# A change to a kernel

A Trainium2 kernel in raw Bass. Each change is traced through the code before it is run; then its result is given, and at the end why.

## The inputs

From the reference program:

~~~python
kernel_name = 'mk_adaln_d1_jaxref_r8_0735a8'
_drawn_inputs = setup_inputs
def setup_inputs(seed: int=0):
    np.random.seed(seed)
    _w = jnp.asarray
    def _L0_attn_setup():
        import jax, jax.numpy as jnp
        import numpy as np
        B, T, D = (4, 512, 128)
        def _ssm(v, A, C):
            decay = jax.nn.sigmoid(A)
            vT = jnp.swapaxes(v, 0, 1)
            def step(h, vt):
                h = decay * h + vt
                return (h, h)
            h0 = jnp.zeros(vT.shape[1:], dtype=v.dtype)
            _, hs = jax.lax.scan(step, h0, vT)
            return jnp.swapaxes(hs, 0, 1) * C
        key = jax.random.key(seed)
        ks = jax.random.split(key, 7)
        s_in = 1.0 / np.sqrt(D)
        return {'x': jax.random.normal(ks[0], (B, T, D), dtype=jnp.float32), 'W_in': jax.random.uniform(ks[1], (D, 2 * D), jnp.float32, -s_in, s_in), 'b_in': jax.random.uniform(ks[2], (2 * D,), jnp.float32, -s_in, s_in), 'A': jax.random.normal(ks[3], (D,), dtype=jnp.float32), 'C': jax.random.normal(ks[4], (D,), dtype=jnp.float32), 'W_out': jax.random.uniform(ks[5], (D, D), jnp.float32, -s_in, s_in), 'b_out': jax.random.uniform(ks[6], (D,), jnp.float32, -s_in, s_in)}
    _L0_attn_in = _L0_attn_setup()
    def _L0_ffn_setup():
        import jax, jax.numpy as jnp
        import numpy as np
        THRESHOLD = 0.1
        key = jax.random.key(seed)
        k1, k2, k3 = jax.random.split(key, 3)
        B, S, D, E = (4, 512, 128, 8)
        inputs = jax.random.normal(k1, (B, S, D), dtype=jnp.float32)
        gate_w = jax.random.normal(k2, (D, E), dtype=jnp.float32) * 0.02
        gate_b = jnp.zeros((E,), dtype=jnp.float32)
        expert_w = jax.random.normal(k3, (E, D, D), dtype=jnp.float32) * 0.02
        expert_b = jnp.zeros((E, D), dtype=jnp.float32)
        return {'inputs': inputs, 'gate_w': gate_w, 'gate_b': gate_b, 'expert_w': expert_w, 'expert_b': expert_b}
    _L0_ffn_in = _L0_ffn_setup()
    _L0_c = _w((lambda *s: np.random.randn(*s).astype(np.float32) * 0.05)(8, 128))
    _L0_wmod = _w((lambda *s: np.random.randn(*s).astype(np.float32) * 0.05)(128, 6 * 128) * 128 ** (-0.5))
    _d = {'L0_attn_x': _L0_attn_in['x'], 'L0_attn_W_in': _L0_attn_in['W_in'], 'L0_attn_b_in': _L0_attn_in['b_in'], 'L0_attn_A': _L0_attn_in['A'], 'L0_attn_C': _L0_attn_in['C'], 'L0_attn_W_out': _L0_attn_in['W_out'], 'L0_attn_b_out': _L0_attn_in['b_out'], 'L0_ffn_gate_w': _L0_ffn_in['gate_w'], 'L0_ffn_gate_b': _L0_ffn_in['gate_b'], 'L0_ffn_expert_w': _L0_ffn_in['expert_w'], 'L0_ffn_expert_b': _L0_ffn_in['expert_b'], 'L0_c': _L0_c, 'L0_wmod': _L0_wmod}
    _x0 = _d['L0_attn_x']
    _d['L0_attn_x'] = jax.random.normal(jax.random.fold_in(jax.random.key(seed), 1), (8, 1024, 128), dtype=_x0.dtype)
    del _x0
    return _d
def setup_inputs(seed=0):
    import zlib
    import numpy as np
    out = dict(_drawn_inputs(seed))
    spreads = {'L0_ffn_gate_b': (0.0, 0.8), 'L0_ffn_expert_b': (0.0, 0.777)}
    factors = {'L0_attn_b_in': 3.692, 'L0_attn_b_out': 4.289, 'L0_ffn_gate_w': 4.616}
    for name, (base, spread) in spreads.items():
        noise = np.random.default_rng([zlib.crc32(name.encode()), seed]).standard_normal(out[name].shape)
        drawn = base * np.exp(spread * noise) if base else spread * noise
        out[name] = jnp.asarray(drawn.astype(out[name].dtype))
    for name, factor in factors.items():
        out[name] = (out[name] * factor).astype(out[name].dtype)
    return out
~~~

## The kernel

This version passes the check below. Parts that the changes do not touch are left out, as marked.

~~~python
# ... lines 1 to 10 stand in the diff
P = 128
TILES = 4
GROUP = TILES * P
# ... lines 14 to 20 stand in the diff
DVE_HALF = 7
PART = 32
def adaln_kernel(nc, x_d, w_in_d, b_in_d, a_d, c_skip_d, w_out_d, b_out_d, gate_w_d, gate_b_d,
                 expert_w_d, expert_b_d, cond_d, wmod_d, out_d):
    batches, seq, d = x_d.shape
    experts = gate_w_d.shape[1]
    groups = batches * seq // GROUP
    per_batch = seq // GROUP
    assert d == P and experts == 8 and per_batch == 2 and groups % SLOTS == 0
    TE = TILES * experts
    first_looped, looped = 1, groups - SLOTS
    x_g = x_d.rearrange("b t d -> (b t) d").rearrange("(g j p) d -> g p j d", j=TILES, p=P)
    out_g = out_d.rearrange("b t d -> (b t) d").rearrange("(g j p) d -> g p j d", j=TILES, p=P)
    with ExitStack() as ctx:
        def sb(name, shape, dt=F32):
            return ctx.enter_context(nc.sbuf_tensor(name, shape, dt))
        def bank(name):
            return ctx.enter_context(nc.psum_tensor(name, [P, 512], F32))
        def sem(name):
            return ctx.enter_context(nc.semaphore(name))
        ident = sb("ident", [P, P])
        w_in = sb("w_in", [P, 2 * P])
        wmod = sb("wmod", [P, 6 * P])
        w_out = sb("w_out", [P, P])
# ... lines 45 to 51 stand in the diff
        expert_b = sb("expert_b", [3 * TE, TILES * P])
        expert_b_parts = sb("expert_b_parts", [3 * TE, TILES * P], F32R)
        cond = sb("cond", [batches, P])
        cond_tanh = sb("cond_tanh", [batches, P])
# ... lines 56 to 63 left out
        decay = sb("decay", [P, 1])
# ... lines 65 to 71 left out
        b_v_parts = sb("b_v_parts", [3 * PART, P], BF16)
        ones_bf = sb("ones_bf", [3 * PART, GROUP], BF16)
        gab_parts = sb("gab_parts", [3 * PART, P], BF16)
        pick_bf = sb("pick_bf", [3 * PART, batches, P], BF16)
# ... lines 76 to 80 left out
        x_in = sb("x_in", [P, SLOTS, GROUP])
        x1 = sb("x1", [P, SLOTS, GROUP])
        xn1 = sb("xn1", [P, 2, GROUP])
        xn2 = sb("xn2", [P, 2, GROUP])
        h1_t = sb("h1_t", [P, 2, GROUP])
        h2_t = sb("h2_t", [P, 2, GROUP])
        h2_hi = sb("h2_hi", [P, 2, GROUP], F32R)
        h2_lo = sb("h2_lo", [P, 2, GROUP], F32R)
        hs = sb("hs", [P, 2, GROUP])
        gate_th = sb("gate_th", [P, 2, GROUP])
# ... lines 91 to 104 stand in the diff
        l_sum = sb("l_sum", [P, TILES])
        keep = sb("keep", [P, TILES, experts])
        w_sum = sb("w_sum", [P, TILES])
        w_inv = sb("w_inv", [P, TILES])
        w_kept = sb("w_kept", [P, TILES, experts])
        wts = sb("wts", [P, 2, TILES, experts])
        w_parts = sb("w_parts", [P, 3, TE], F32R)
        w_parts_t = sb("w_parts_t", [3 * TE, 2, P], F32R)
        z = sb("z", [P, 2, TILES, experts, P])
        mix = sb("mix", [P, 2, TILES, P])
        mix_g = sb("mix_g", [P, 2, TILES, P])
        ring = [bank(f"ring{r}") for r in range(RING)]
        bank_a = bank("bank_a")
        bank_b = bank("bank_b")
        bank_v = bank("bank_v")
# ... lines 120 to 122 left out
        late_in = sem("late_in")
# ... lines 124 to 130 left out
        hi_ready = sem("hi_ready")
        gb_ready = sem("gb_ready")
        picks_ready = sem("picks_ready")
        silu2_ready = sem("silu2_ready")
# ... lines 135 to 140 stand in the diff
        silu_t_done = sem("silu_t_done")
        mod_done = sem("mod_done")
        ga_done = sem("ga_done")
# ... lines 144 to 150 stand in the diff
        xn1_ready = sem("xn1_ready")
        xn2_ready = sem("xn2_ready")
        xt_ready = sem("xt_ready")
        h1_ready = sem("h1_ready")
        v_ready = sem("v_ready")
        g_ready = sem("g_ready")
        scan_done = sem("scan_done")
        gate_done = sem("gate_done")
        y_ready = sem("y_ready")
        o_ready = sem("o_ready")
        x1_ready = sem("x1_ready")
        x1t_ready = sem("x1t_ready")
# ... lines 163 to 173 stand in the diff
        bias_ready = sem("bias_ready")
# ... lines 175 to 181 stand in the diff
        out_ready = sem("out_ready")
        out_sent = sem("out_sent")
        x1_free = sem("x1_free")
        block = ctx.enter_context(nc.Block())
        def steps(eng, step, first, last):
            for s in range(first, first_looped):
                step(s, 0)
            with eng.Fori(0, looped // SLOTS) as i:
                for s in range(first_looped, first_looped + SLOTS):
                    step(s, i)
            for s in range(first_looped + looped, last + 1):
                step(s, 0)
        def wait_apart(eng, *waits):
            waits = [(semaphore, v if isinstance(v, int) else eng.to_reg(v)) for semaphore, v in waits]
            eng.wait_ge(ident_ready, 1)
            for semaphore, value in waits:
                eng.wait_ge(semaphore, value)
# ... lines 199 to 202 left out
        def slot_of(buf, g):
            if isinstance(g, int):
                return by_tile(buf[:, g % SLOTS, :])
            return buf[:, bass.ds(g % SLOTS, 1), :].rearrange("p s (j n) -> p (s j) n", j=TILES)
        @block.sync
        def _(sp):
            def arrived(g):
                sp.wait_ge(x_loaded, 16 * (g + 1))
                sp.sem_inc(x_ready, 1)
# ... lines 212 to 220 stand in the diff
                sp.wait_ge(out_sent, 16 * (g + 1))
                sp.sem_inc(x1_free, 1)
            load(0)
            sp.sem_inc(x1_free, SLOTS)
            sp.dma_start(cond[:, :], cond_d).then_inc(cond_in, 16)
            sp.dma_start(wmod[:, :], wmod_d).then_inc(cond_in, 16)
            sp.dma_start(w_in[:, :], w_in_d).then_inc(early_in, 16)
# ... lines 228 to 241 stand in the diff
        @block.gpsimd
        def _(pool):
            nc.gpsimd.memset(ident[:, :], 0.0).then_inc(ident_zero, 1)
            nc.gpsimd.memset(expert_b[:, :], 0.0).then_inc(zeroed, 1)
            pool.wait_ge(ident_zero, 1)
            nc.gpsimd.affine_select(out=ident[:, :], in_=ident[:, :], compare_op=ALU.not_equal,
                                    fill=1.0, base=0, pattern=[[-1, P]],
# ... lines 249 to 262 stand in the diff
                    pool.wait_ge(e_used[k % RING], 2 * g + k // RING + 1 + 2 * q)
                nc.gpsimd.tensor_tensor(z[:, g % 2, t, 0:4, :], z[:, g % 2, t, 0:4, :],
                                        z[:, g % 2, t, 4:8, :], ALU.add).then_inc(pair_added, 1)
            def step(s, i):
                q = SLOTS * i
                g1, g0, gt = s + 1, s, s - 1
                E, T = 0 <= g0 < groups, 0 <= gt < groups
                if g1 >= 2:
                    if g1 < groups:
                        wait_apart(pool, (rstd_ready, g1 + 3 + q), (x1t_ready, g1 - 1 + q))
                else:
                    pool.wait_ge(rstd_ready, g1 + 3)
                if 0 <= g1 < groups:
                    norm(x1, g1 % SLOTS, xn2, g1, 0).then_inc(xn2_ready, 1)
                if 0 <= g1 + 2 < groups:
                    if g1 >= 0:
                        wait_apart(pool, (xt_ready, g1 + 1 + q))
                    norm(x_in, (g1 + 2) % SLOTS, xn1, g1, TILES).then_inc(xn1_ready, 1)
                if E:
                    fold(g0, 0, q)
                    fold(g0, 1, q)
                if T:
                    wait_apart(pool, (mix_ready, gt + 1 + q))
                    if gt == 0:
                        pool.wait_ge(gb_ready, 1)
                    b = gt // per_batch + (SLOTS // per_batch) * i
                    nc.gpsimd.tensor_tensor(
                        mix_g[:, gt % 2], mix[:, gt % 2],
                        gb_all[:, bass.ds(b, 1), :].to_broadcast([P, TILES, P]),
                        ALU.mult).then_inc(mixg_ready, 1)
                if E:
                    pool.wait_ge(pair_added, 4 * g0 + 2 + 4 * q)
                    nc.gpsimd.tensor_tensor(z[:, g0 % 2, 0:2, 0:2, :], z[:, g0 % 2, 0:2, 0:2, :],
                                            z[:, g0 % 2, 0:2, 2:4, :], ALU.add).then_inc(pair_added, 1)
                    fold(g0, 2, q)
                if s == -3:
                    pool.wait_ge(hi_ready, 1)
                    nc.gpsimd.tensor_tensor(expert_w_lo[:, :], expert_w[:, :],
                                            expert_w_hi[:, :].bitcast(F32),
                                            ALU.subtract).then_inc(lo_ready, 1)
            steps(pool, step, -3, groups)
        @block.scalar
        def _(act):
            def column(v):
                return v.rearrange("(p o) -> p o", o=1)
            def row(v):
                return v.rearrange("(o n) -> o n", o=1)
            act.dma_start(a_col[:, :], column(a_d)).then_inc(early_in, 16)
            act.dma_start(b_gate[:, :], column(b_in_d[P:2 * P])).then_inc(early_in, 16)
            act.dma_start(c_col[:, :], column(c_skip_d)).then_inc(early_in, 16)
            act.dma_start(b_v_row[:, :], row(b_in_d[0:P])).then_inc(early_in, 16)
# ... lines 314 to 320 stand in the diff
                    expert_w_d[4 * h:4 * h + 4].rearrange("e d n -> d e n")).then_inc(late_in, 16)
            act.wait_ge(cond_in, 32)
            act.wait_ge(early_in, 16 * 6)
            nc.scalar.activation(cond_tanh[:, :], cond[:, :], ACT.Tanh, scale=0.5)
# ... lines 325 to 330 left out
            for part in range(3):
                for t in range(TILES):
                    r = part * TE + t * experts
                    act.dma_start(expert_b[r:r + experts, t * P:(t + 1) * P], expert_b_d).then_inc(bias_in, 16)
            def late_prep():
                act.wait_ge(late_in, 16 * 5)
# ... lines 337 to 340 left out
                for h in range(2):
                    last = nc.scalar.copy(gb_all[:, 4 * h:4 * h + 4, :],
                                          ring[2 + h][:, :].rearrange("p (b n) -> p b n", b=4))
                last.then_inc(gb_ready, 1)
            def mod(k, b):
                return mod_cols[:, k, bass.ds(b, 1)]
            def weigh(g0, k, q):
                r, t, h = k % RING, k // 2, k % 2
                act.wait_ge(e_ready[r], 2 * g0 + k // RING + 1 + 2 * q)
                for e in range(4 * h, 4 * h + 4):
                    last = nc.scalar.activation(
                        z[:, g0 % 2, t, e, :], ring[r][:, (e % 4) * P:(e % 4 + 1) * P], ACT.Copy,
                        scale=wts[:, g0 % 2, t, e:e + 1])
                last.then_inc(e_used[r], 1)
            def step(s, i):
                q = SLOTS * i
                g2, g1, g0, gt = s + 2, s + 1, s, s - 1
                bq = (SLOTS // per_batch) * i
                A, B, E, T = 0 <= g2 < groups, 0 <= g1 < groups, 0 <= g0 < groups, 0 <= gt < groups
                if s == -2:
                    late_prep()
                if T:
                    weigh(gt, 6, q)
                if A:
# ... lines 365 to 367 left out
                    nc.scalar.activation(gate_th[:, g2 % 2, :], bank_g[:, :], ACT.Tanh,
                                         bias=b_gate_half[:, 0:1], scale=0.5).then_inc(gate_done, 1)
# ... lines 370 to 374 left out
                if B:
                    if g1 >= 2:
                        wait_apart(act, (x1t_ready, g1 + 1 + q), (h2_split, g1 - 1 + q),
                                   (e_ready[RING - 1], 2 * g1 - 2 + 2 * q))
                    else:
                        act.wait_ge(x1t_ready, g1 + 1)
                    b = g1 // per_batch + bq
                    nc.scalar.activation(h2_t[:, g1 % 2, :], bank_b[:, :], ACT.Identity,
                                         bias=mod(2, b), scale=mod(3, b))
                    nc.scalar.activation(h2_hi[:, g1 % 2, :], bank_b[:, :], ACT.Identity,
# ... lines 385 to 389 left out
                if 0 <= g2 + 1 < groups:
# ... lines 391 to 396 left out
                    b = (g2 + 1) // per_batch + bq
                    nc.scalar.activation(h1_t[:, (g2 + 1) % 2, :], bank_a[:, :], ACT.Identity,
                                         bias=mod(0, b), scale=mod(1, b)).then_inc(h1_ready, 1)
                if E:
                    act.wait_ge(wt_ready, g0 + 1 + q)
                    nc.scalar.copy(w_parts_t[:, g0 % 2, :], bank_g[0:3 * TE, 0:P]).then_inc(wt_copied, 1)
                if B:
                    act.wait_ge(sub_ready, g1 + 1 + q)
                    nc.scalar.activation(l_exp[:, :, :], l_sub[:, :, :], ACT.Exp).then_inc(exp_ready, 1)
            steps(act, step, -3, groups)
        @block.vector
        def _(dve):
            vec = nc.vector
            made = [0]
            def prep(ins):
                made[0] += 1
                ins.then_inc(prep_step, 1)
                dve.wait_ge(prep_step, made[0])
            def split_rows(src, rest, mid, dst, n):
                prep(vec.tensor_copy(dst[0:n, :], src))
                prep(vec.tensor_tensor(rest, src, dst[0:n, :], ALU.subtract))
                prep(vec.tensor_copy(dst[PART:PART + n, :], rest))
                prep(vec.tensor_copy(mid, dst[PART:PART + n, :]))
                prep(vec.tensor_tensor(rest, rest, mid, ALU.subtract))
                return vec.tensor_copy(dst[2 * PART:2 * PART + n, :], rest)
            def picks():
                one_hot = ident[0:batches, 0:batches].unsqueeze(2).to_broadcast([batches, batches, P])
# ... lines 424 to 426 left out
                for part in range(3):
                    last = vec.tensor_copy(pick_bf[PART * part:PART * part + batches, :, :], one_hot)
                last.then_inc(picks_ready, 1)
            def modulation():
                dve.wait_ge(mod_done, 1)
                for k, plus in ((0, 0.0), (1, 1.0), (2, 0.0), (3, 1.0)):
                    last = vec.tensor_scalar(mod_cols[:, k, :], bank_b[:, k * batches:(k + 1) * batches],
                                             plus, None, ALU.add)
                last.then_inc(mod_ready, 1)
                dve.wait_ge(mod_done, 2)
                rows = bank_v[0:batches, 0:2 * P]
                prep(vec.tensor_scalar(g_sign[:, :], rows, 0.0, 2.0, ALU.is_ge, ALU.mult))
                prep(vec.tensor_scalar(g_sign[:, :], g_sign[:, :], -1.0, None, ALU.add))
                prep(vec.tensor_tensor(g_abs[:, :], g_sign[:, :], rows, ALU.mult))
                vec.scalar_tensor_tensor(out=g_rows[:, :], in0=g_abs[:, :], scalar=GATE_FLOOR,
                                         in1=g_sign[:, :], op0=ALU.max, op1=ALU.mult).then_inc(guarded, 1)
            def v_bias():
                prep(vec.tensor_scalar(decay[:, :], a_tanh[:, :], 0.5, 0.5, ALU.mult, ALU.add))
                split_rows(b_v_row[:, :], res_row[:, :], res_row_mid[:, :], b_v_parts, 1) \
# ... lines 446 to 451 stand in the diff
                    vec.tensor_tensor(w_outg[:, 4 * h:4 * h + 4, :],
                                      ring[h][:, :].rearrange("p (b n) -> p b n", b=4),
                                      w_outc[:, :].unsqueeze(1).to_broadcast([P, 4, P]), ALU.mult)
                prep(vec.tensor_tensor(res_rows[:, :], g_rows[:, 0:P], b_out_row[:, :], ALU.mult))
                split_rows(res_rows[:, :], res_rows[:, :], res_rows_mid[:, :], gab_parts, batches) \
                    .then_inc(outw_ready, 1)
            def bias_parts():
                dve.wait_ge(hi_ready, 2)
                low = slice(2 * TE, 3 * TE)
                vec.tensor_tensor(expert_b_parts[low, :], expert_b[low, :],
                                  expert_b_parts[low, :].bitcast(F32), ALU.subtract) \
# ... lines 463 to 469 stand in the diff
                    dve.wait_ge(root_step, ROOT * (pair + 2) + n + ROOT * q)
# ... lines 471 to 588 stand in the diff
                    bias_parts()
                if A:
                    dve.wait_ge(o_ready, g2 + 1 + q)
                    dve.wait_ge(x1_free, g2 + 1 + q)
                    vec.tensor_tensor(x1[:, g2 % SLOTS, :], bank_a[:, :], x_in[:, g2 % SLOTS, :],
                                      ALU.add).then_inc(x1_ready, 1)
# ... lines 595 to 608 stand in the diff
                        root(n, g2, q)
                    if n == 0 and T:
                        dve.wait_ge(pair_added, 4 * gt + 4 + 4 * q)
                        dve.wait_ge(e_used[3], 2 * gt + 2 + 2 * q)
# ... lines 613 to 655 stand in the diff
        @block.tensor
        def _(pe):
            mm = nc.tensor.matmul
            pe.wait_ge(ident_ready, 1)
# ... lines 660 to 664 left out
            for k, section in enumerate((0, 1, 3, 4)):
                last = mm(bank_b[:, k * batches:(k + 1) * batches],
                          wmod[:, section * P:(section + 1) * P], silu_t[:, :], start=True, stop=True)
            last.then_inc(mod_done, 1)
            for k, section in enumerate((2, 5)):
                last = mm(bank_v[0:batches, k * P:(k + 1) * P], silu_t[:, :],
                          wmod[:, section * P:(section + 1) * P], start=True, stop=True)
            last.then_inc(mod_done, 1)
            def gate_rows():
                pe.wait_ge(picks_ready, 1)
                pe.wait_ge(guarded, 1)
                for k, done in ((0, ga_done), (1, gb_done)):
                    for b in range(batches):
                        last = mm(ring[2 * k + b // 4][:, (b % 4) * P:(b % 4 + 1) * P], pick[:, b, :],
                                  g_rows[:, k * P:(k + 1) * P], start=True, stop=True)
                    last.then_inc(done, 1)
            def turn(bank_x, src, par, done):
                for j in range(TILES):
                    last = nc.tensor.transpose(bank_x[:, j * P:(j + 1) * P], tile(src, par, j), ident[:, :])
                last.then_inc(done, 1)
            def half(k, g0, q):
                r, t, h = k % RING, k // 2, k % 2
                if g0 >= 1 or k >= RING:
                    pe.wait_ge(e_used[r], 2 * g0 + k // RING + 2 * q)
                cols = slice(4 * h * P, (4 * h + 4) * P)
                hi, lo = tile(h2_hi, g0 % 2, t), tile(h2_lo, g0 % 2, t)
                mm(ring[r][:, :], hi, expert_w_hi[:, cols], start=True, stop=False)
                mm(ring[r][:, :], hi, expert_w_lo[:, cols], start=False, stop=False)
                mm(ring[r][:, :], lo, expert_w_hi[:, cols], start=False, stop=True).then_inc(e_ready[r], 1)
            def step(s, i):
                q = SLOTS * i
                g2, g1, g0, gt = s + 2, s + 1, s, s - 1
                bq = (SLOTS // per_batch) * i
                A, B, E, T = 0 <= g2 < groups, 0 <= g1 < groups, 0 <= g0 < groups, 0 <= gt < groups
# ... lines 699 to 706 left out
                if A:
# ... lines 708 to 711 left out
                    elif not E:
                        pe.wait_ge(scan_done, g2)
                    mm(bank_v[:, :], b_v_parts[:, :], ones_bf[:, :], start=True, stop=False)
                    mm(bank_v[:, :], w_in[:, 0:P], h1_t[:, g2 % 2, :], start=False,
                       stop=True).then_inc(v_ready, 1)
                    if g0 >= 1:
                        pe.wait_ge(wt_copied, g0 + q)
                    mm(bank_g[:, :], w_in[:, P:2 * P], h1_t[:, g2 % 2, :], start=True,
# ... lines 720 to 724 left out
                if T:
                    pe.wait_ge(wt_copied, gt + 1 + q)
                    if gt == 0:
                        pe.wait_ge(bias_parts_ready, 1)
                    if A:
                        pe.wait_ge(scan_done, g2 + 1 + q)
                    else:
                        pe.wait_ge(mix_ready, gt)
                    mm(bank_v[:, :], w_parts_t[:, gt % 2, :], expert_b_parts[:, :], start=True,
                       stop=True).then_inc(bias_ready, 1)
                if A:
# ... lines 736 to 738 left out
                    b = g2 // per_batch + bq
                    mm(bank_a[:, :], pick_bf[:, bass.ds(b, 1), :].rearrange("p b n -> p (b n)"),
                       gab_parts[:, :].unsqueeze(1).to_broadcast([3 * PART, TILES, P]),
                       start=True, stop=False)
                    for j in range(TILES):
                        last = mm(bank_a[:, j * P:(j + 1) * P], tile(y_t, g2 % 2, j),
                                  w_outg[:, bass.ds(b, 1), :].rearrange("p b n -> p (b n)"),
                                  start=False, stop=(j == TILES - 1))
                    last.then_inc(o_ready, 1)
# ... lines 748 to 763 stand in the diff
                    if g2 >= 0:
                        pe.wait_ge(x1_ready, g2 + 1 + q)
                    turn(bank_a, xn1, (g2 + 1) % 2, xt_ready)
                if E:
                    half(5, g0, q)
                    pe.wait_ge(wp_ready, g0 + 1 + q)
                    pe.wait_ge(gate_done, min(g2 + 1, groups) + q)
                    nc.tensor.transpose(bank_g[0:3 * TE, 0:P],
# ... lines 772 to 775 left out
            steps(pe, step, -3, groups)
# ... lines 777 to 797 left out
~~~

## The check

Each version is built for the chip and then run in the instruction-level simulator with its race detector on. The run must end, and the outputs must be finite and agree with the reference within bounds. A version can fail by a data race, a semaphore race, a deadlock, NaN or inf, wrong values, a read of memory that it has not written, or a refusal by the build. The simulator fills memory that was never written with NaN and refuses most reads of bytes that still belong to an earlier tile.

## Change 1, to the kernel above

~~~diff
--- before.py
+++ after.py
@@ -1,10 +1,10 @@
 from contextlib import ExitStack
 import concourse.bass as bass
 from concourse import mybir
+I32 = mybir.dt.int32
 F32 = mybir.dt.float32
 F32R = mybir.dt.float32r
 BF16 = mybir.dt.bfloat16
-I32 = mybir.dt.int32
 ALU = mybir.AluOpType
 ACT = mybir.ActivationFunctionType
 AX = mybir.AxisListType
@@ -14,7 +14,9 @@
 LN_EPS = 1e-5
 THRESHOLD = 0.1
 GATE_FLOOR = 0.25
-RSQRT_SEED = float(0x5F3759DF)
+RSQRT_SEED = float(0x5F1FFFF9)
+RSQRT_C, RSQRT_D = 0.703952253, 2.38924456
+LAST_SCALE = 0.375
 SLOTS = 4
 RING = 4
 HALVES = 8
@@ -45,7 +47,10 @@
         w_outc = sb("w_outc", [P, P])
         w_outg = sb("w_outg", [P, batches, P])
         gate_w = sb("gate_w", [P, experts])
-        gate_b = sb("gate_b", [P, experts])
+        gate_b = sb("gate_b", [1, TE])
+        gate_b_rest = sb("gate_b_rest", [1, TE])
+        gate_b_mid = sb("gate_b_mid", [1, TE])
+        gate_b_parts = sb("gate_b_parts", [3 * PART, TE], BF16)
         expert_w = sb("expert_w", [P, experts * P])
         expert_w_hi = sb("expert_w_hi", [P, experts * P], F32R)
         expert_w_lo = sb("expert_w_lo", [P, experts * P], F32R)
@@ -91,14 +96,12 @@
         y_t = sb("y_t", [P, 2, GROUP])
         bn1 = sb("bn1", [P, TILES, 6])
         bn2 = sb("bn2", [P, TILES, 6])
-        mean_var = sb("mean_var", [P, 2 * TILES, 2])
+        mean_var = sb("mean_var", [P, 2, 2 * TILES, 2])
         var_e = sb("var_e", [P, 2 * TILES])
         half_bits = sb("half_bits", [P, 2 * TILES], I32)
         guess = sb("guess", [P, 2 * TILES])
         guess_t = sb("guess_t", [P, 2 * TILES])
         rstd = sb("rstd", [P, 2, 2 * TILES])
-        neg_mean = sb("neg_mean", [P, 2, 2 * TILES])
-        logit = sb("logit", [P, TILES, experts])
         l_max = sb("l_max", [P, TILES])
         l_sub = sb("l_sub", [P, TILES, experts])
         l_exp = sb("l_exp", [P, TILES, experts])
@@ -135,6 +138,7 @@
         mod_ready = sem("mod_ready")
         guarded = sem("guarded")
         v_bias_ready = sem("v_bias_ready")
+        gate_b_ready = sem("gate_b_ready")
         outw_ready = sem("outw_ready")
         bias_parts_ready = sem("bias_parts_ready")
         prep_step = sem("prep_step")
@@ -144,7 +148,8 @@
         gb_done = sem("gb_done")
         x_loaded = sem("x_loaded")
         x_ready = sem("x_ready")
-        bn_done = sem("bn_done")
+        bn1_done = sem("bn1_done")
+        bn2_done = sem("bn2_done")
         stats_done = sem("stats_done")
         root_step = sem("root_step")
         rstd_ready = sem("rstd_ready")
@@ -163,11 +168,11 @@
         h2_ready = sem("h2_ready")
         h2_split = sem("h2_split")
         logit_ready = sem("logit_ready")
-        logit_read = sem("logit_read")
         router_step = sem("router_step")
         sub_ready = sem("sub_ready")
         exp_ready = sem("exp_ready")
         w_ready = sem("w_ready")
+        hi_part_ready = sem("hi_part_ready")
         wp_ready = sem("wp_ready")
         wt_ready = sem("wt_ready")
         wt_copied = sem("wt_copied")
@@ -175,7 +180,6 @@
         e_ready = [sem(f"e_ready{r}") for r in range(RING)]
         e_used = [sem(f"e_used{r}") for r in range(RING)]
         pair_added = sem("pair_added")
-        chain_step = sem("chain_step")
         mix_step = sem("mix_step")
         mix_ready = sem("mix_ready")
         mixg_ready = sem("mixg_ready")
@@ -212,9 +216,9 @@
             def load(g):
                 sp.dma_start(slot_of(x_in, g), x_g[g]).then_inc(x_loaded, 16)
             def refill(g):
-                arrived(g + SLOTS - 1)
                 wait_apart(sp, (x1_ready, g + 1))
                 sp.dma_start(slot_of(x_in, g), x_g[g + SLOTS]).then_inc(x_loaded, 16)
+                arrived(g + SLOTS)
             def store(g):
                 wait_apart(sp, (out_ready, g + 1))
                 sp.dma_start(out_g[g], slot_of(x1, g)).then_inc(out_sent, 16)
@@ -228,14 +232,14 @@
             for g in range(1, SLOTS):
                 arrived(g - 1)
                 load(g)
+            arrived(SLOTS - 1)
             head = 3
             for g in range(head):
                 refill(g)
             with sp.Fori(0, groups - SLOTS - head) as g:
                 store(g)
                 refill(g + head)
-            arrived(groups - 1)
-            sp.sem_inc(x_ready, 1)
+            sp.sem_inc(x_ready, 2)
             with sp.Fori(groups - SLOTS - head, groups) as g:
                 store(g)
             sp.wait_ge(out_sent, 16 * groups)
@@ -249,14 +253,15 @@
                                     channel_multiplier=1).then_inc(ident_ready, 1)
             nc.gpsimd.memset(b_v_parts[:, :], 0.0)
             nc.gpsimd.memset(gab_parts[:, :], 0.0)
+            nc.gpsimd.memset(gate_b_parts[:, :], 0.0)
             nc.gpsimd.memset(ones_bf[:, :], 1.0)
             nc.gpsimd.memset(pick_bf[:, :, :], 0.0).then_inc(zeroed, 1)
             def norm(src, slot_src, dst, pair, col):
                 for j in range(TILES):
                     last = nc.gpsimd.tensor_scalar(
                         tile(dst, pair % 2, j), tile(src, slot_src, j),
-                        neg_mean[:, pair % 2, col + j:col + j + 1],
-                        rstd[:, pair % 2, col + j:col + j + 1], ALU.add, ALU.mult)
+                        mean_var[:, pair % 2, col + j, 0:1],
+                        rstd[:, pair % 2, col + j:col + j + 1], ALU.subtract, ALU.mult)
                 return last
             def fold(g, t, q):
                 for k in (2 * t, 2 * t + 1):
@@ -314,7 +319,8 @@
             act.dma_start(b_out_row[:, :], row(b_out_d).to_broadcast([batches, P])).then_inc(early_in, 16)
             act.dma_start(w_out[:, :], w_out_d).then_inc(late_in, 16)
             act.dma_start(gate_w[:, :], gate_w_d).then_inc(late_in, 16)
-            act.dma_start(gate_b[:, :], row(gate_b_d).to_broadcast([P, experts])).then_inc(late_in, 16)
+            act.dma_start(gate_b[:, :].rearrange("o (j e) -> o j e", j=TILES),
+                          row(gate_b_d).unsqueeze(1).to_broadcast([1, TILES, experts])).then_inc(late_in, 16)
             for h in range(2):
                 act.dma_start(
                     expert_w[:, h * 512:(h + 1) * 512].rearrange("p (e n) -> p e n", e=4),
@@ -446,6 +452,8 @@
                     .then_inc(v_bias_ready, 1)
             def out_weights():
                 dve.wait_ge(late_in, 16 * 5)
+                split_rows(gate_b[:, :], gate_b_rest[:, :], gate_b_mid[:, :], gate_b_parts, 1) \
+                    .then_inc(gate_b_ready, 1)
                 prep(vec.tensor_scalar(w_outc[:, :], w_out[:, :], c_half[:, 0:1], None, ALU.mult))
                 dve.wait_ge(ga_done, 1)
                 for h in range(2):
@@ -463,7 +471,7 @@
                     .then_inc(bias_parts_ready, 1)
             def stats(buf, g, bn, j):
                 return vec.bn_stats(bn[:, j, :], tile(buf, g % SLOTS, j))
-            ROOT = 11
+            ROOT = 9
             def root(n, pair, q):
                 par = pair % 2
                 if n:
@@ -471,118 +479,119 @@
                 else:
                     dve.wait_ge(stats_done, pair + 3 + q)
                 if n == 0:
-                    vec.tensor_scalar(neg_mean[:, par, :], mean_var[:, :, 0], -1.0, None, ALU.mult)
-                    ins = vec.tensor_scalar(var_e[:, :], mean_var[:, :, 1], LN_EPS, None, ALU.add)
+                    ins = vec.tensor_scalar(var_e[:, :], mean_var[:, par, :, 1], LN_EPS, None, ALU.add)
                 elif n == 1:
                     ins = vec.tensor_scalar(half_bits[:, :], var_e[:, :].bitcast(I32), 1, None,
                                             ALU.logical_shift_right)
                 elif n == 2:
                     ins = vec.tensor_scalar(guess[:, :].bitcast(I32), half_bits[:, :], -1.0, RSQRT_SEED,
                                             ALU.mult, ALU.add)
-                elif n % 3 == 0:
-                    ins = vec.scalar_tensor_tensor(out=guess_t[:, :], in0=guess[:, :], scalar=-0.5,
-                                                   in1=guess[:, :], op0=ALU.mult, op1=ALU.mult)
-                elif n % 3 == 1:
+                elif n == 3:
+                    ins = vec.scalar_tensor_tensor(out=guess_t[:, :], in0=guess[:, :],
+                                                   scalar=-LAST_SCALE * RSQRT_C, in1=guess[:, :],
+                                                   op0=ALU.mult, op1=ALU.mult)
+                elif n == 5:
+                    ins = vec.scalar_tensor_tensor(out=guess[:, :], in0=guess_t[:, :],
+                                                   scalar=LAST_SCALE * RSQRT_C * RSQRT_D, in1=guess[:, :],
+                                                   op0=ALU.add, op1=ALU.mult)
+                elif n == 6:
+                    ins = vec.scalar_tensor_tensor(out=guess_t[:, :], in0=guess[:, :],
+                                                   scalar=LAST_SCALE ** -2, in1=guess[:, :],
+                                                   op0=ALU.mult, op1=ALU.mult)
+                elif n in (4, 7):
                     ins = vec.tensor_tensor(guess_t[:, :], guess_t[:, :], var_e[:, :], ALU.mult)
+                elif n == 8:
+                    ins = vec.scalar_tensor_tensor(out=guess_t[:, :], in0=guess_t[:, :], scalar=-10.0 / 3.0,
+                                                   in1=guess_t[:, :], op0=ALU.add, op1=ALU.mult)
                 else:
-                    dst = rstd[:, par, :] if n == ROOT else guess[:, :]
-                    ins = vec.scalar_tensor_tensor(out=dst, in0=guess_t[:, :], scalar=1.5,
+                    ins = vec.scalar_tensor_tensor(out=rstd[:, par, :], in0=guess_t[:, :], scalar=5.0,
                                                    in1=guess[:, :], op0=ALU.add, op1=ALU.mult)
                 ins.then_inc(rstd_ready if n == ROOT else root_step, 1)
-            ROUTER, ROUTER_ALL = 7, 11
+            ROUTER, ROUTER_ALL = 6, 10
             def router(n, g, q):
                 def before(k):
                     dve.wait_ge(router_step, ROUTER * g + k + ROUTER * q)
                 spread = [P, TILES, experts]
+                logit = bank_b[:, 0:TE].rearrange("p (j e) -> p j e", j=TILES)
                 if n == 0:
                     dve.wait_ge(logit_ready, g + 1 + q)
-                    vec.tensor_tensor(logit[:, :, :],
-                                      bank_b[:, 0:TE].rearrange("p (j e) -> p j e", j=TILES),
-                                      gate_b[:, :].unsqueeze(1).to_broadcast(spread),
-                                      ALU.add).then_inc(logit_read, 1)
+                    vec.tensor_reduce(l_max[:, :], logit, AX.X, ALU.max).then_inc(router_step, 1)
                 elif n == 1:
-                    dve.wait_ge(logit_read, g + 1 + q)
-                    vec.tensor_reduce(l_max[:, :], logit[:, :, :], AX.X, ALU.max).then_inc(router_step, 1)
-                elif n == 2:
                     before(1)
-                    vec.tensor_tensor(l_sub[:, :, :], logit[:, :, :],
+                    vec.tensor_tensor(l_sub[:, :, :], logit,
                                       l_max[:, :].unsqueeze(2).to_broadcast(spread),
                                       ALU.subtract).then_inc(sub_ready, 1)
-                elif n == 3:
+                elif n == 2:
                     dve.wait_ge(exp_ready, g + 1 + q)
                     vec.tensor_reduce(l_sum[:, :], l_exp[:, :, :], AX.X, ALU.add).then_inc(router_step, 1)
-                elif n == 4:
+                elif n == 3:
                     before(2)
                     vec.scalar_tensor_tensor(out=keep[:, :, :], in0=l_sum[:, :].unsqueeze(2).to_broadcast(spread),
                                              scalar=THRESHOLD, in1=l_exp[:, :, :],
                                              op0=ALU.mult, op1=ALU.is_le).then_inc(router_step, 1)
-                elif n == 5:
+                elif n == 4:
                     before(3)
                     vec.tensor_tensor(w_kept[:, :, :], keep[:, :, :], l_exp[:, :, :],
                                       ALU.mult).then_inc(router_step, 1)
-                elif n == 6:
+                elif n == 5:
                     before(4)
                     vec.tensor_reduce(w_sum[:, :], w_kept[:, :, :], AX.X, ALU.add).then_inc(router_step, 1)
-                elif n == 7:
+                elif n == 6:
                     before(5)
                     vec.reciprocal(w_inv[:, :], w_sum[:, :]).then_inc(router_step, 1)
-                elif n == 8:
+                elif n == 7:
                     before(6)
                     if g >= 2:
                         dve.wait_ge(e_used[2], 2 * g - 2 + 2 * q)
                     vec.tensor_tensor(wts[:, g % 2], w_kept[:, :, :],
                                       w_inv[:, :].unsqueeze(2).to_broadcast(spread),
                                       ALU.mult).then_inc(w_ready, 1)
-                elif n == 9:
+                elif n == 8:
                     dve.wait_ge(w_ready, g + 1 + q)
                     if g >= 1:
                         dve.wait_ge(wt_ready, g + q)
                     vec.tensor_copy(w_parts[:, 0:3:2, :],
                                     wts[:, g % 2].rearrange("p j e -> p (j e)").unsqueeze(1)
-                                    .to_broadcast([P, 2, TE])).then_inc(router_step, 1)
+                                    .to_broadcast([P, 2, TE])).then_inc(hi_part_ready, 1)
                 else:
-                    before(7)
+                    dve.wait_ge(hi_part_ready, g + 1 + q)
                     vec.tensor_tensor(w_parts[:, 1, :], wts[:, g % 2].rearrange("p j e -> p (j e)"),
                                       w_parts[:, 0, :].bitcast(F32), ALU.subtract).then_inc(wp_ready, 1)
-            def chain(n, g, q):
+            def weigh_last(n, g, q):
                 if n == 0:
                     dve.wait_ge(e_ready[3], 2 * g + 2 + 2 * q)
                     dve.wait_ge(e_used[2], 2 * g + 2 + 2 * q)
-                else:
-                    dve.wait_ge(chain_step, 3 * g + n + 3 * q)
                 ins = vec.scalar_tensor_tensor(
-                    out=z[:, g % 2, 3, 0, :], in0=ring[3][:, n * P:(n + 1) * P],
-                    scalar=wts[:, g % 2, 3, 4 + n:5 + n], in1=z[:, g % 2, 3, 0, :],
+                    out=z[:, g % 2, 3, n, :], in0=ring[3][:, n * P:(n + 1) * P],
+                    scalar=wts[:, g % 2, 3, 4 + n:5 + n], in1=z[:, g % 2, 3, n, :],
                     op0=ALU.mult, op1=ALU.add)
-                ins.then_inc(e_used[3] if n == 3 else chain_step, 1)
+                if n == 3:
+                    ins.then_inc(e_used[3], 1)
             def step(s, i):
                 q = SLOTS * i
                 g2, g1, gt = s + 2, s + 1, s - 1
                 A, B, T = 0 <= g2 < groups, 0 <= g1 < groups, 0 <= gt < groups
                 next_norm = 0 <= g2 + 2 < groups
-                if T:
-                    chain(0, gt, q)
+                more_x = 0 <= g2 + 3 < groups
+                def x_stats(j):
+                    if more_x:
+                        if j == 0:
+                            dve.wait_ge(x_ready, g2 + 4 + q)
+                        ins = stats(x_in, g2 + 3, bn1, j)
+                        if j == TILES - 1:
+                            ins.then_inc(bn1_done, 1)
                 if A:
+                    dve.wait_ge(gate_done, g2 + 1 + q)
                     dve.wait_ge(scan_done, g2 + 1 + q)
-                    dve.wait_ge(gate_done, g2 + 1 + q)
                     vec.scalar_tensor_tensor(out=y_t[:, g2 % 2, :], in0=gate_th[:, g2 % 2, :], scalar=1.0,
                                              in1=hs[:, g2 % 2, :], op0=ALU.add,
                                              op1=ALU.mult).then_inc(y_ready, 1)
                 if T:
-                    chain(1, gt, q)
+                    for n in range(4):
+                        weigh_last(n, gt, q)
                     dve.wait_ge(pair_added, 4 * gt + 3 + 4 * q)
                     vec.tensor_tensor(mix[:, gt % 2, 0:2, :], z[:, gt % 2, 0:2, 0, :],
                                       z[:, gt % 2, 0:2, 1, :], ALU.add)
-                    chain(2, gt, q)
-                if next_norm:
-                    dve.wait_ge(x_ready, g2 + 3 + q)
-                    for j in range(2):
-                        last = stats(x_in, g2 + 2, bn1, j)
-                if T:
-                    chain(3, gt, q)
-                if next_norm:
-                    for j in range(2, TILES):
-                        last = stats(x_in, g2 + 2, bn1, j)
                 if g2 == 0:
                     out_weights()
                 if g1 == 0:
@@ -595,14 +604,17 @@
                     dve.wait_ge(x1_ready, g2 + 1 + q)
                     for j in range(TILES):
                         last = stats(x1, g2, bn2, j)
+                    last.then_inc(bn2_done, 1)
                 if A or next_norm:
-                    last.then_inc(bn_done, 1)
-                    wait_apart(dve, (bn_done, g2 + 3 + q))
+                    if A:
+                        wait_apart(dve, (bn2_done, g2 + 1 + q))
+                    else:
+                        dve.wait_ge(bn1_done, g2 + 3)
                     for j in range(TILES):
                         if A:
-                            last = vec.bn_aggr(mean_var[:, j, :], bn2[:, j, :])
+                            last = vec.bn_aggr(mean_var[:, g2 % 2, j, :], bn2[:, j, :])
                         if next_norm:
-                            last = vec.bn_aggr(mean_var[:, TILES + j, :], bn1[:, j, :])
+                            last = vec.bn_aggr(mean_var[:, g2 % 2, TILES + j, :], bn1[:, j, :])
                     last.then_inc(stats_done, 1)
                 for n in range(ROOT + 1):
                     if A or next_norm:
@@ -613,43 +625,50 @@
                         vec.tensor_reduce(mix[:, gt % 2, 2:4, :],
                                           z[:, gt % 2, 2:4, 0:4, :].rearrange("p t e n -> p t n e"),
                                           AX.X, ALU.add).then_inc(mix_step, 1)
-                    if n == 1 and T:
+                    if n == 1:
+                        x_stats(0)
+                    if n == 2 and T:
                         dve.wait_ge(bias_ready, gt + 1 + q)
                         dve.wait_ge(mix_step, gt + 1 + q)
                         vec.tensor_tensor(mix[:, gt % 2], mix[:, gt % 2], by_tile(bank_v[:, :]),
                                           ALU.add).then_inc(mix_ready, 1)
-                    if n == 2 and B:
+                    if n == 3:
+                        x_stats(1)
+                    if n == 4 and B:
                         dve.wait_ge(h2_ready, g1 + 1 + q)
                         vec.tensor_tensor(h2_lo[:, g1 % 2, :], h2_t[:, g1 % 2, :],
                                           h2_hi[:, g1 % 2, :].bitcast(F32),
                                           ALU.subtract).then_inc(h2_split, 1)
-                    if 3 <= n < 6 and B:
-                        router(n - 3, g1, q)
-                    if n == 6 and 0 <= g2 + 1 < groups:
-                        if g2 + 1 == 0:
-                            v_bias()
-                        dve.wait_ge(v_ready, g2 + 2 + q)
-                        if (g2 + 1) % per_batch:
-                            dve.wait_ge(scan_done, g2 + 1 + q)
-                        vec.tensor_tensor_scan(
-                            hs[:, (g2 + 1) % 2, :], decay[:, 0:1].to_broadcast([P, GROUP]), bank_v[:, :],
-                            hs[:, g2 % 2, GROUP - 1:GROUP] if (g2 + 1) % per_batch else 0.0,
-                            ALU.mult, ALU.add).then_inc(scan_done, 1)
-                    if n >= 7 and B:
-                        router(n - 4, g1, q)
-                    if n == 9 and T:
+                    if n == 5:
+                        x_stats(2)
+                    if n >= 6 and n < 8 and B:
+                        router(n - 6, g1, q)
+                    if n == 8:
+                        x_stats(3)
+                if 0 <= g2 + 1 < groups:
+                    if g2 + 1 == 0:
+                        v_bias()
+                    dve.wait_ge(v_ready, g2 + 2 + q)
+                    if (g2 + 1) % per_batch:
+                        dve.wait_ge(scan_done, g2 + 1 + q)
+                    vec.tensor_tensor_scan(
+                        hs[:, (g2 + 1) % 2, :], decay[:, 0:1].to_broadcast([P, GROUP]), bank_v[:, :],
+                        hs[:, g2 % 2, GROUP - 1:GROUP] if (g2 + 1) % per_batch else 0.0,
+                        ALU.mult, ALU.add).then_inc(scan_done, 1)
+                for n in range(2, ROUTER_ALL):
+                    if B:
+                        router(n, g1, q)
+                    if n == 3 and T:
                         dve.wait_ge(mixg_ready, gt + 1 + q)
                         vec.tensor_tensor(x1[:, gt % SLOTS, :],
                                           mix_g[:, gt % 2].rearrange("p j n -> p (j n)"),
                                           x1[:, gt % SLOTS, :], ALU.add).then_inc(out_ready, 1)
-                if B:
-                    for n in range(ROOT - 3, ROUTER_ALL):
-                        router(n, g1, q)
-            vec.memset(mean_var[:, :, :], 1.0)
+            vec.memset(mean_var[:, :, :, :], 1.0)
             picks()
             dve.wait_ge(tanh_ready, 1)
             vec.scalar_tensor_tensor(out=cond_silu2[:, :], in0=cond_tanh[:, :], scalar=1.0,
                                      in1=cond[:, :], op0=ALU.add, op1=ALU.mult).then_inc(silu2_ready, 1)
+            step(-5, 0)
             step(-4, 0)
             modulation()
             steps(dve, step, -3, groups)
@@ -748,16 +767,19 @@
                 if B:
                     pe.wait_ge(xn2_ready, g1 + 1 + q)
                     if g1 >= 1:
-                        pe.wait_ge(logit_read, g1 + q)
+                        pe.wait_ge(sub_ready, g1 + q)
                     turn(bank_b, xn2, g1 % 2, x1t_ready)
                 if E:
                     half(3, g0, q)
                     half(4, g0, q)
                 if B:
                     pe.wait_ge(h2_ready, g1 + 1 + q)
+                    if g1 == 0:
+                        pe.wait_ge(gate_b_ready, 1)
+                    mm(bank_b[:, 0:TE], ones_bf[:, 0:P], gate_b_parts[:, :], start=True, stop=False)
                     for j in range(TILES):
                         last = mm(bank_b[:, j * experts:(j + 1) * experts], tile(h2_t, g1 % 2, j),
-                                  gate_w[:, :], start=True, stop=True)
+                                  gate_w[:, :], start=False, stop=(j == TILES - 1))
                     last.then_inc(logit_ready, 1)
                 if 0 <= g2 + 1 < groups:
                     pe.wait_ge(xn1_ready, g2 + 2 + q)
~~~

### Trace

1. The diff, hunk by hunk.
- I32 moves; the seed, `RSQRT_C`, `RSQRT_D` and `LAST_SCALE` are set.
- `gate_b` becomes [1, 32], with rest, mid and a bf16 `gate_b_parts` [96, 32].
- `mean_var` gains a parity axis; `neg_mean` and `logit` go.
- Semaphores: `gate_b_ready`, `bn1_done`, `bn2_done`, `hi_part_ready` in; `bn_done`, `logit_read`, `chain_step` out.
- SP: `arrived` moves behind each refill's load; the final extra increment is 2.
- Pool: one memset more; `norm` subtracts `mean_var` directly.
- ACT: `gate_b` DMA with a broadcast source.
- DVE: split of `gate_b`, new root (9), router (6/10) on `bank_b`, `weigh_last` in place of `chain`, `x_stats` one group earlier, the scan after the root loop, and `step(-5, 0)`.
- PE: `sub_ready` guards `bank_b`; a bias matmul opens the logit group.

2. Loop ranges. groups = 16 and looped = 12, so s = 1..12 run in Fori and 13..16 after it. Flags in the loop use static s, up to 4, so `more_x` holds at real s = 11 and 12. There g2+3 is 16 and 17, and `dve.wait_ge(x_ready, g2 + 4 + q)` asks for 17 and 18. SP gives 0..3 by `arrived` at the start, 4..6 in the head and 7..15 in the nine loop trips: 16. `sp.sem_inc(x_ready, 2)` makes 18. The two surplus reads hit slots 0 and 1, still holding groups 12 and 13, which no refill overwrites. Their bn1 result is either aggregated into unused columns at s = 12 or dropped. Counts agree.

3. Can SP and DVE block each other? DVE at step s needs group g2+3, loaded by refill(g2-1). That needs x1_ready g2, given one step earlier, and follows store(g2-4), which needs out_ready g2-3, group s-2, given at step s-1. At g2 = 1 the need is x_ready 5, refill(0), x1_ready 1 from g2 = 0. For `x1_free` g2+1, store(g2-4) comes after refill(g2-2), which needs x1_ready g2-1 and its own load. Neither closes a cycle. Each load is waited for before the next is issued, so an `x_loaded` threshold cannot be filled by a later DMA.

4. bn1 first trips. Step -5: g2 = -3, only `more_x` is true; it waits x_ready 1, writes bn1 for group 0, bn1_done 1. Step -4: `dve.wait_ge(bn1_done, g2 + 3)` is 1, then the aggregate into parity 0, columns 4..7, then bn1 for group 1. Step -3 waits 2, parity 1. At g2 = 0 only bn2_done 1 is waited for. Is bn1 complete there? The bn2 instructions follow bn1's on the VectorE queue, which the Trainium skill's PSUM page calls strict FIFO, and completion of the later one is awaited. The rewrite of bn1 at n = 1 comes after root's `stats_done` wait, which covers the aggregates reading it.

5. `mean_var` contents and reuse. `vec.memset(mean_var[:, :, :, :], 1.0)` fills both parities, so columns 0..3 at pairs -2 and -1 are 1.0. Could `bn_aggr` for pair p overwrite a mean Pool still reads for pair p-2? Before the aggregate DVE waits for `o_ready` p+1. That output needs h1 of group p, its transpose, and xn1 of group p, which is exactly Pool's norm of pair p-2. The xn2 norm of that pair is earlier on Pool, and each core handles its own partitions in order. Pairs -2 and -1 have no earlier reader. At p = 14 and 15 groups 14 and 15 still pass xn1. Closed. Pool's `rstd_ready` wait also covers the mean, written before rstd on DVE; both pointer scalars are F32.

6. Root arithmetic. Steps 0..8 increment `root_step`, nine, matching ROOT; n = 9 goes to `rstd_ready`. n = 3..5 give guess = s·c·y(d − v·y²) with s = 0.375. n = 6 divides by s²: y1². n = 7 gives u. n = 8 gives (u − 10/3)u. n = 9 gives (u² − 10u/3 + 5)·0.375·y1 = y1(15 − 10u + 3u²)/8, the third-order step for the inverse root. At u = 1 the factor is 8/8. The integer seed passes through fp32, whose rounding of some tens of units is negligible against the seed error. The values stay right.

7. `gate_b`. The DMA destination [1, 4, 8] matches the source, and `late_in` still has five DMAs. `split_rows` writes rows 0, 32 and 64; the other rows are zeroed by the Pool memset, before the `zeroed` increment on `pick_bf`. Which count `picks()` waits for stands in left-out lines; the pick writes need the same one. DVE splits at g2 = 0 (s = -2) before waiting for `ga_done`; PE waits for `gate_b_ready` at g1 = 0 (s = -1). No cycle.

8. Logit accumulation. The bias matmul, start=True, covers columns 0:32 on all 128 partitions: stationary [96, 128] ones, moving [96, 32]. The four slices then come with start=False on set bits, so they add; the whole-bank bit clear hurts nothing, as no other group is open in `bank_b`. `h2_ready` precedes it as it did the old first matmul; its increment is in left-out lines.

9. Router on PSUM. n = 0 and 1 each read `bank_b` as their only PSUM tensor, which the VectorE rule allows. Who holds PE off? `pe.wait_ge(sub_ready, g1 + q)`, incremented by the second reader. PE at s needs group s, done at DVE step s-1, n = 7, before that step's scan wait on PE's `v_ready` of step s: no cycle. Increments on `router_step` are n = 0, 2, 3, 4, 5, 6, six; before(1..6) name each producer. `hi_part_ready` g+1 replaces the seventh. Calls 0, 1 then 2..9 cover ten.

10. `weigh_last`. Four updates now hit z[3, 0..3] separately. Each base value was written by ACT's weigh of k = 6, awaited by `e_used[2]` 2g+2; `e_ready[3]` 2g+2 covers the bank. The reduce over 0:4 gives the same sum, and the `e_used[3]` wait, on the last of four, covers them. No column depends on another, so losing `chain_step` leaves nothing unordered.

11. Moved work. y needs only gate and scan, and now precedes the weighing, so it waits for less. The scan still follows mix, h2_lo and the sub step, and still precedes the `exp_ready` wait. hs parity (g2+1)%2 was read by y of g2-1, earlier on DVE than the scan of g2, whose `scan_done` is awaited before y of g2; the carry waits for `scan_done`. The out add waits for `mixg_ready`, still after mix and the exp wait. PE's guard for v over `bank_v` is partly left out, but its increments keep their meaning.

12. Forecast. No count, order or operand fails in the printed lines. The riskiest new access is Pool reading `mean_var` directly while DVE aggregates two pairs later; DVE's `dve.wait_ge(o_ready, g2 + 1 + q)` closes it. The surplus x_ready trips close by the increment of 2. The version is expected to pass; the remaining doubt lies in left-out waits.

Verdict before the run: it passes the check (chance of passing: 88 in 100).

### Result

The version passed the check.

## Why change 1 passed

A near version deadlocked:

~~~text
DeadlockException: Deadlock detected!
simulate(): machine quiescent with 11 timeline(s) still parked — deadlock:
  Core 0: DVE waits for SP, SP waits for DVE.
  The program has branches, so an instruction said to be still to come may never run.
  Core 0: DVE is stuck at I-1400 (BNStats, kernel.py:473): x_ready (Sem126) is 6 and must be >= 7. SP I-112 (EventSemaphore) would add 1, but comes 5 instructions after I-2693, where SP is stuck; 2 more instructions would add to it.
[cut]
~~~

From that version to this one:

~~~diff
--- before.py
+++ after.py
@@ -217,7 +217,7 @@
                 sp.dma_start(slot_of(x_in, g), x_g[g]).then_inc(x_loaded, 16)
             def refill(g):
-                arrived(g + SLOTS - 1)
                 wait_apart(sp, (x1_ready, g + 1))
                 sp.dma_start(slot_of(x_in, g), x_g[g + SLOTS]).then_inc(x_loaded, 16)
+                arrived(g + SLOTS)
             def store(g):
                 wait_apart(sp, (out_ready, g + 1))
@@ -233,4 +233,5 @@
                 arrived(g - 1)
                 load(g)
+            arrived(SLOTS - 1)
             head = 3
             for g in range(head):
@@ -239,5 +240,4 @@
                 store(g)
                 refill(g + head)
-            arrived(groups - 1)
             sp.sem_inc(x_ready, 2)
             with sp.Fori(groups - SLOTS - head, groups) as g:
~~~

The easiest place to break was the reach of `x_stats`: VectorE now waits `dve.wait_ge(x_ready, g2 + 4 + q)`, one group earlier than before.

The near version shows the failure. Its `refill(g)` ran `arrived(g + SLOTS - 1)` first, so three start arrivals plus `refill(0)` to `refill(2)` gave x_ready 6. Step s = 1 (g2 = 3) needs 7: the message's "is 6 and must be >= 7". The seventh increment stood in `refill(3)`, behind `store(0)`, which waits for out_ready 1. VectorE gives that later in the same step. The message does not name SP's wait, but its increment coming 5 instructions on fits `store(0)`'s out_ready wait (likely).

Here `arrived(g + SLOTS)` follows the load and `arrived(SLOTS - 1)` precedes the head, so x_ready reaches 7 in `refill(2)`. That needs x1_ready 3, given at step s = 0. In general step s needs `refill(s + 1)`: x1_ready s+2, and through `store(s - 2)` out_ready s-1, both given at step s-1. The total is 16, and `sp.sem_inc(x_ready, 2)` covers the waits for 17 and 18.

The rule, from the code and message: an increment must not sit behind a wait that only the waiter's later instructions satisfy.

The trace in hindsight. Step 3 decided it: it asked whether SP and VectorE could block each other and followed `refill(g2-1)` and `store(g2-4)` back to increments of the previous step. Step 2's totals, 16 plus 2, recount correctly. Step 12 ranks the `mean_var` reuse as riskiest, while the near version broke at the x_ready order that step 3 had closed. Steps 7, 8, 11 and 12 leave points to left-out lines: the `zeroed` wait in `picks()`, the `h2_ready` increment and part of the `bank_v` guard. The pass settles these for the simulator only; a chip run is not run.

To carry over. When a consumer is moved one group ahead of its producer queue, list for its first steady trip every wait that the producer passes before the needed increment, and check that none of them depends on the consumer's instructions behind its own wait.
